# A change to a kernel

A Trainium2 kernel in raw Bass for eight cores. Each change is traced through the code before it is run; then its result is given, and at the end why.

## The inputs

The reference program's inputs, by name, type and shape, before any split over the cores:

~~~text
L0_attn_x: float32 [8, 2048, 1024]
L0_attn_fwd_a_logit: float32 [1024]
L0_attn_fwd_Wx: float32 [1024, 1024]
L0_attn_fwd_bx: float32 [1024]
L0_attn_fwd_Wgx: float32 [1024, 1024]
L0_attn_fwd_bgx: float32 [1024]
L0_attn_fwd_Wga: float32 [1024, 1024]
L0_attn_fwd_bga: float32 [1024]
L0_attn_fwd_Wo: float32 [1024, 1024]
L0_attn_fwd_bo: float32 [1024]
L0_attn_bwd_a_logit: float32 [1024]
L0_attn_bwd_Wx: float32 [1024, 1024]
L0_attn_bwd_bx: float32 [1024]
L0_attn_bwd_Wgx: float32 [1024, 1024]
L0_attn_bwd_bgx: float32 [1024]
L0_attn_bwd_Wga: float32 [1024, 1024]
L0_attn_bwd_bga: float32 [1024]
L0_attn_bwd_Wo: float32 [1024, 1024]
L0_attn_bwd_bo: float32 [1024]
L0_attn_ld_W: float32 [1024, 1024]
L0_attn_ld_b: float32 [1024]
L0_ffn_weights: float32 [1024, 1024]
L0_ffn_scale: float32 [1024]
L0_ffn_bias: float32 [1024]
~~~

## The kernel

This version passes the check below.

~~~python
import numpy as np
import concourse.bass as bass
import concourse.mybir as mybir
from concourse.bass_utils import run_bass_kernel_spmd
F32 = mybir.dt.float32
BF16 = mybir.dt.bfloat16
AF = mybir.ActivationFunctionType
ALU = mybir.AluOpType
D = 1024
S = 2048
B = 8
CH = 8
NT = 4
EPS = 1e-5
VEC_NAMES = ["af", "ab", "bxf", "bxb", "bgxf", "bgxb", "bgaf", "bgab",
             "bof", "bob"]
VCOL = {n: i * 8 for i, n in enumerate(VEC_NAMES)}
W_NAMES = ["Wxf", "Wxb", "Wgxf", "Wgxb", "Wgaf", "Wgab", "Wof", "Wob", "Wld", "Wffn"]
PLAN = []
for q in range(4):
    PLAN += [("L", 4 * q), ("L", 4 * q + 1), ("L", 4 * q + 2)]
    if q < 3:
        PLAN += [("T", 4 * q, 0), ("L", 4 * q + 3)]
        for g in range(4):
            PLAN += [("W", q + 1, 2 * g), ("T", 4 * q + g, 1), ("W", q + 1, 2 * g + 1), ("F", 4 * q + g)]
            PLAN += [("T", 4 * q + g + 1, 0)] * (g < 3)
LAST = list(range(12, 16))
PLAN += [("T", 12, None), ("L", 15), ("T", 13, None), ("F", 12), ("T", 14, None), ("F", 13), ("T", 15, None),
         ("F", 14), ("F", 15)]
PLAN_ACT = list(PLAN)
for i in range(1, len(PLAN)):
    if PLAN[i][0] == "T" and PLAN[i][1] < 12 and PLAN[i - 1][0] != "L":
        PLAN_ACT[i - 1], PLAN_ACT[i] = PLAN[i], PLAN[i - 1]
def build_program():
    nc = bass.Bass("TRN2", target_bir_lowering=False)
    x_hbm = nc.dram_tensor("x", [128, 4 * 4096], F32, kind="ExternalInput")
    xt_hbm = nc.dram_tensor("xt", [S, D], F32, kind="ExternalInput")
    rows_hbm = nc.dram_tensor("rows", [3, D], F32, kind="ExternalInput")
    w_hbm = {}
    for wn in W_NAMES:
        w_hbm[wn] = nc.dram_tensor(wn, [128, CH * D], F32, kind="ExternalInput")
    vecs_hbm = nc.dram_tensor("vecs", [128, 8 * len(VEC_NAMES)], F32, kind="ExternalInput")
    out_hbm = nc.dram_tensor("out", [S, D], F32, kind="ExternalOutput")
    A1 = nc.alloc_sbuf_tensor("A1", [128, 16384], BF16)
    A2 = nc.alloc_sbuf_tensor("A2", [128, 16384], BF16)
    A3 = nc.alloc_sbuf_tensor("A3", [128, 16384], BF16)
    A4 = nc.alloc_sbuf_tensor("A4", [128, 16384], BF16)
    A5 = nc.alloc_sbuf_tensor("A5", [128, 16384], BF16)
    SL = nc.alloc_sbuf_tensor("SL", [128, 4096], BF16)
    WO = nc.alloc_sbuf_tensor("WO", [128, 16384], BF16)
    ldb_sb = nc.alloc_sbuf_tensor("ldb_sb", [128, 1024], F32)
    unit_sb = nc.alloc_sbuf_tensor("unit_sb", [128, 128], BF16)
    wt_sb = nc.alloc_sbuf_tensor("wt_sb", [128, 512], F32)
    stat_sb = nc.alloc_sbuf_tensor("stat_sb", [128, 2 * 16 * 5], F32)
    vecs_sb = nc.alloc_sbuf_tensor("vecs_sb", [128, 8 * len(VEC_NAMES)], F32)
    dvec_sb = nc.alloc_sbuf_tensor("dvec_sb", [128, 48], F32)
    ps = nc.alloc_psum_tensor("ps", [128, 4096], F32)
    def f32v(arena, byte_off, n):
        return arena.ap()[:, byte_off // 2: byte_off // 2 + 2 * n].bitcast(F32)
    def vcol(nm, o):
        return vecs_sb[:, VCOL[nm] + o: VCOL[nm] + o + 1]
    def bank(b, n=1):
        return ps.ap()[:, b * 512:(b + n) * 512]
    def wtile(base_ap, o, k):
        return base_ap[:, o * 1024 + k * 128: o * 1024 + (k + 1) * 128]
    def slab(wn, o):
        return w_hbm[wn].ap()[:, o * 1024:(o + 1) * 1024]
    def pair(ap2):
        return ap2.rearrange("p (c t) -> p c t", c=2)
    eps_ap = dvec_sb[:, 40:41]
    xp_ap = [f32v(A5, 4096 * i, 1024) for i in range(8)]
    xg3 = A1.ap().rearrange("p (k t) -> p k t", k=CH)
    gx_ap = [f32v(A4, 0, 2048), f32v(A5, 0, 2048)]
    ga_ap = [f32v(A4, 8192, 2048), f32v(A5, 8192, 2048)]
    ab_ap = [f32v(A4, 16384, 2048), f32v(A5, 16384, 2048)]
    slab_ap = [SL.ap()[:, i * 1024:(i + 1) * 1024] for i in range(4)]
    wof, wob = WO.ap()[:, 0:8192], WO.ap()[:, 8192:16384]
    wld = A3.ap()[:, 0:8192]
    def rowslab(base, k):
        return base[:, k * 1024:(k + 1) * 1024]
    def wsg(k):
        return (A4 if k < 4 else A5).ap()[:, 12288 + (k % 4) * 1024: 12288 + (k % 4 + 1) * 1024]
    def xf(i):
        return f32v(SL, (i % 2) * 4096, 1024) if i in (2, 3) else f32v(A4, (i % 2) * 4096, 1024)
    def g2(k):
        return A5.ap()[:, k * 512:(k + 1) * 512]
    def xr(t):
        return f32v(A4, 8192 + (t % 4) * 4096, 1024)
    def x1(t):
        base = A5.ap()[:, 4096:8192] if t < 12 else A2.ap()[:, 0:4096]
        return base[:, (t % 4) * 1024:(t % 4 + 1) * 1024]
    def x1t(q):
        base = A5.ap()[:, 8192:12288] if q < 3 else A2.ap()[:, 4096:8192]
        return base.rearrange("p (k t) -> p k t", k=CH)
    def ff(t):
        if t >= 12:
            return f32v(A1, (t - 12) * 4096, 1024)
        return f32v(SL, (t % 4) * 4096, 1024) if t % 4 < 2 else f32v(A3, 8192 + (t % 4) * 4096, 1024)
    fsc_row, fbi_row = f32v(A3, 24576, 1024), f32v(A3, 28672, 1024)
    def stat(norm, t, j):
        c = (norm * 16 + t) * 5 + j
        return stat_sb[:, c:c + 1]
    def tokens(hbm, t):
        return hbm.ap()[t * 128:(t + 1) * 128, :]
    TILES = [it for it in PLAN if it[0] in ("L", "F")]
    def tile_pair(it):
        return bank(4 + 2 * (TILES.index(it) % 2), 2)
    def turn_bank(t, h):
        return bank(3) if t < 12 else bank(2 * (t % 2), 2)
    def wbank(q, o):
        return bank(o if q == 0 else (8 * q + o) % 3)
    sem = nc.alloc_semaphore
    d_vecs = sem("d_vecs")
    d_xp = [sem(f"d_xp{i}") for i in range(8)]
    d_xp0b = sem("d_xp0b")
    d_wx = [sem(f"d_wx{i}") for i in range(16)]
    d_slab = [sem(f"d_slab{i}") for i in range(4)]
    d_wo = [sem(f"d_wo{i}") for i in range(16)]
    d_wld = [sem(f"d_wld{i}") for i in range(8)]
    d_wt = sem("d_wt")
    d_xf = [sem(f"d_xf{i}") for i in range(4)]
    d_xr = [sem(f"d_xr{i}") for i in range(4)]
    d_rows = [sem(f"d_rows{i}") for i in range(3)]
    d_out = [sem(f"d_out{i}") for i in range(4)]
    d_last = [sem(f"d_last{i}") for i in range(len(LAST))]
    s_const = sem("s_const")
    s_ae = sem("s_ae")
    s_dvec = sem("s_dvec")
    s_warm = sem("s_warm")
    s_gelu = sem("s_gelu")
    s_p2 = sem("s_p2")
    s_xb = sem("s_xb")
    s_gx = sem("s_gx")
    s_ga = sem("s_ga")
    s_sig = sem("s_sig")
    s_a = sem("s_a")
    s_asq = sem("s_asq")
    s_t = sem("s_t")
    s_gxx = sem("s_gxx")
    s_xin = sem("s_xin")
    s_scan = sem("s_scan")
    s_sgn = sem("s_sgn")
    s_rows = sem("s_rows")
    s_wo = sem("s_wo")
    s_u = sem("s_u")
    s_g2 = sem("s_g2")
    s_xx = sem("s_xx")
    s_ld = sem("s_ld")
    s_r1 = sem("s_r1")
    s_sq1 = sem("s_sq1")
    s_m1 = sem("s_m1")
    s_var1 = sem("s_var1")
    s_ln1 = sem("s_ln1")
    s_rstd1 = sem("s_rstd1")
    s_x1 = sem("s_x1")
    s_unit = sem("s_unit")
    s_turn = sem("s_turn")
    s_x1t = sem("s_x1t")
    s_turn_end = sem("s_turn_end")
    s_x1t_end = sem("s_x1t_end")
    s_ff = sem("s_ff")
    s_fs = sem("s_fs")
    s_fb = sem("s_fb")
    s_rl = sem("s_rl")
    s_r2 = sem("s_r2")
    s_sq2 = sem("s_sq2")
    s_m2 = sem("s_m2")
    s_var2 = sem("s_var2")
    s_ln2 = sem("s_ln2")
    s_rstd2 = sem("s_rstd2")
    s_nm2 = sem("s_nm2")
    s_o = sem("s_o")
    s_mean_end = sem("s_mean_end")
    s_nm14 = sem("s_nm14")
    s_o14 = sem("s_o14")
    s_o_dve = sem("s_o_dve")
    def store(e, t):
        e.wait_ge(s_o, t + 1)
        e.dma_start(tokens(out_hbm, t), ff(t)).then_inc(d_out[t % 4], 16)
    def load_xf(e, i):
        if i in (2, 3):
            e.wait_ge(s_gx, 16)
            e.wait_ge(s_ga, 16)
        if i >= 4:
            e.wait_ge(s_u, 2 * i - 6 if i < 6 else 2 * i - 2)
        e.dma_start(xf(i), x_hbm.ap()[:, i * 1024:(i + 1) * 1024]).then_inc(d_xf[i if i < 4 else i % 2], 16)
    def load_xr(e, t):
        e.dma_start(xr(t), tokens(xt_hbm, t)).then_inc(d_xr[t % 4], 16)
    def sync_program(e):
        x0 = x_hbm.ap()[:, 0:1024]
        e.dma_start(xp_ap[0][:, 0:512], x0[:, 0:512]).then_inc(d_xp[0], 16)
        e.dma_start(xp_ap[0][:, 512:1024], x0[:, 512:1024]).then_inc(d_xp0b, 16)
        for j in range(1, 16):
            if j == 4:
                e.wait_ge(d_wx[5], 16)
            if j >= 8:
                e.wait_ge(s_gelu, j - 6)
            e.dma_start(xp_ap[j % 8], x_hbm.ap()[:, j * 1024:(j + 1) * 1024]).then_inc(d_xp[j % 8], 16)
        e.dma_start(ldb_sb[:], row(0)).then_inc(d_rows[0], 16)
        for n in range(16):
            if n > 0:
                e.wait_ge(s_sgn, n)
            e.dma_start(wt_sb[:], w_hbm["Wffn"].ap()[:, n * 512:(n + 1) * 512]).then_inc(d_wt, 16)
        e.wait_ge(s_scan, 15)
        for i in range(4):
            load_xf(e, i)
        load_xr(e, 0)
        e.wait_ge(d_wld[4], 16)
        for t in range(1, 4):
            load_xr(e, t)
        load_xf(e, 4)
        load_xf(e, 5)
        e.wait_ge(s_gxx, 16)
        e.dma_start(fsc_row, row(1)).then_inc(d_rows[1], 16)
        e.dma_start(fbi_row, row(2)).then_inc(d_rows[2], 16)
        for t in range(16):
            e.wait_ge(s_x1, t + 1)
            if t < 12:
                load_xr(e, t + 4)
            if t % 4 == 3:
                for i in range(t + 3, min(t + 7, 16)):
                    load_xf(e, i)
        for t, s_applied, n in ((12, s_o_dve, 1), (13, s_o_dve, 2), (15, s_o_dve, 3), (14, s_o14, 1)):
            e.wait_ge(s_applied, n)
            e.dma_start(tokens(out_hbm, t), ff(t)).then_inc(d_last[t - LAST[0]], 16)
        for i in range(len(LAST)):
            e.wait_ge(d_last[i], 16)
    def row(j):
        return bass.AP(rows_hbm, j * D, [[0, 128], [1, D]])
    def gpsimd_program(e):
        e.memset(unit_sb[:], 1.0).then_inc(s_unit, 1)
        e.wait_ge(s_unit, 1)
        e.affine_select(out=unit_sb[:], in_=unit_sb[:], pattern=[[1, 128]], compare_op=ALU.is_equal, fill=0.0,
                        base=0, channel_multiplier=-1).then_inc(s_unit, 1)
        for k in range(CH):
            e.dma_start(A4.ap()[:, k * 1024:(k + 1) * 1024], slab("Wxf", k)).then_inc(d_wx[k], 16)
        e.wait_ge(d_xp[5], 32)
        for oc in range(CH):
            e.dma_start(A4.ap()[:, 8192 + oc * 1024: 8192 + (oc + 1) * 1024], slab("Wxb", oc)
                        ).then_inc(d_wx[8 + oc], 16)
        for n in range(16):
            o = n % CH
            names = ("Wgxf", "Wgaf") if n < 8 else ("Wgxb", "Wgab")
            if n >= 2:
                e.wait_ge(s_gx, n - 1)
            e.dma_start(slab_ap[n % 2], slab(names[0], o)).then_inc(d_slab[n % 2], 16)
            if n >= 2:
                e.wait_ge(s_ga, n - 1)
            e.dma_start(slab_ap[2 + n % 2], slab(names[1], o)).then_inc(d_slab[2 + n % 2], 16)
            e.dma_start(WO.ap()[:, n * 1024:(n + 1) * 1024], slab("Wof" if n < 8 else "Wob", o)
                        ).then_inc(d_wo[n], 16)
        e.wait_ge(s_ga, 16)
        e.wait_ge(s_gxx, 12)
        for k in range(CH):
            e.dma_start(rowslab(wld, k), slab("Wld", k)).then_inc(d_wld[k], 16)
        for t in range(LAST[0]):
            store(e, t)
        for i in range(4):
            e.wait_ge(d_out[i], 48)
    def tensor_program(e):
        def fwd(q, o, k):
            return e.matmul(bank(o), A4.ap()[:, k * 1024 + o * 128: k * 1024 + (o + 1) * 128],
                            A1.ap()[:, k * 2048 + q * 512: k * 2048 + (q + 1) * 512],
                            start=k == 0, stop=k == CH - 1)
        for k in range(6):
            e.wait_ge(s_gelu, [1, 2, 3, 3, 4, 4][k])
            e.wait_ge(d_wx[k], 16)
            for o in range(CH):
                fwd(0, o, k)
        e.wait_ge(s_gelu, 5)
        for o in range(CH):
            for k in range(6, CH):
                if o == 0:
                    e.wait_ge(d_wx[k], 16)
                mm = fwd(0, o, k)
            mm.then_inc(s_p2, 1)
        for k in range(6):
            if k % 2 == 0:
                e.wait_ge(s_gelu, 6 + k // 2)
            for o in range(4):
                if k == 0:
                    e.wait_ge(s_xb, o + 1)
                fwd(1, o, k)
        e.wait_ge(s_gelu, 9)
        for o in range(4):
            for k in range(6, CH):
                mm = fwd(1, o, k)
            mm.then_inc(s_p2, 1)
        for q in range(1, 4):
            for o in range(4 if q == 1 else 0, CH):
                e.wait_ge(s_xb, 8 * (q - 1) + o + 1)
                for k in range(CH):
                    if o == 0 and k % 2 == 0:
                        e.wait_ge(s_gelu, 4 * q + k // 2 + 2)
                    mm = fwd(q, o, k)
                mm.then_inc(s_p2, 1)
        for o in range(CH):
            e.wait_ge(d_wx[8 + o], 16)
            for q in range(4):
                u = 32 + 4 * o + q
                e.wait_ge(s_xb, u - 7)
                for k in range(CH):
                    mm = e.matmul(bank(u % 8), wtile(A4.ap()[:, 8192:16384], o, k),
                                  A1.ap()[:, k * 2048 + q * 512: k * 2048 + (q + 1) * 512],
                                  start=k == 0, stop=k == CH - 1)
                mm.then_inc(s_p2, 1)
        for n in range(16):
            xb = A2 if n < CH else A3
            for g in range(2):
                if n == 0:
                    e.wait_ge(s_xb, 60 + 4 * g)
                else:
                    e.wait_ge(s_sig, 2 * (n - 1) + g + 1)
                e.wait_ge(d_slab[2 * g + n % 2], 16 * (n // 2 + 1))
                for k in range(CH):
                    for t in range(NT):
                        mm = e.matmul(bank(4 * g + t), slab_ap[2 * g + n % 2][:, k * 128:(k + 1) * 128],
                                      xb.ap()[:, k * 2048 + t * 512: k * 2048 + (t + 1) * 512],
                                      start=k == 0, stop=k == CH - 1)
                mm.then_inc(s_ga if g else s_gx, 1)
        def hcol(arena, q, k):
            return arena.ap()[:, k * 2048 + q * 512: k * 2048 + (q + 1) * 512]
        e.wait_ge(s_scan, 8)
        for o in range(CH):
            e.wait_ge(s_sig, 31 + o // 4)
            e.wait_ge(d_wo[o], 16)
            for k in range(CH):
                e.matmul(bank(o), wtile(wof, o, k), hcol(A1, 0, k), start=k == 0, stop=False)
        for o in range(CH):
            e.wait_ge(d_wo[8 + o], 16)
            for k in range(CH):
                if o == 0:
                    e.wait_ge(s_scan, 8 + k + 1)
                mm = e.matmul(bank(o), wtile(wob, o, k), hcol(A2, 0, k), start=False, stop=k == CH - 1)
            mm.then_inc(s_wo, 1)
        def pair_free(it):
            i = TILES.index(it)
            if i < 2:
                e.wait_ge(s_g2, 6 + 2 * i)
            else:
                before = TILES[i - 2]
                e.wait_ge(s_r1 if before[0] == "L" else s_fs, before[1] + 1)
        def tile_matmuls(it, lhs, rhs, k):
            for h in range(2):
                mm = e.matmul(tile_pair(it)[:, h * 512:(h + 1) * 512], lhs, rhs[:, h * 512:(h + 1) * 512],
                              start=k == 0, stop=k == CH - 1)
            return mm
        for it in PLAN:
            if it[0] == "W":
                q, o = it[1], it[2]
                e.wait_ge(s_g2, 8 * q + o - 2 if (q, o) >= (1, 3) else 3)
                for k in range(CH):
                    e.matmul(wbank(q, o), wtile(wof, o, k), hcol(A1, q, k), start=k == 0, stop=False)
                for k in range(CH):
                    mm = e.matmul(wbank(q, o), wtile(wob, o, k), hcol(A2, q, k), start=False, stop=k == CH - 1)
                mm.then_inc(s_wo, 1)
            elif it[0] == "L":
                t = it[1]
                q, c = t // 4, (t % 4) * 128
                pair_free(it)
                for k in range(CH):
                    if c == 0:
                        e.wait_ge(s_g2, 8 * q + k + 1)
                    if t == 0:
                        e.wait_ge(d_wld[k], 16)
                    mm = tile_matmuls(it, g2(k)[:, c:c + 128], rowslab(wld, k), k)
                mm.then_inc(s_ld, 1)
            elif it[0] == "T":
                t, h = it[1], it[2]
                n = 2 * t + (h or 0)
                if it == ("T", 0, 0):
                    e.wait_ge(s_unit, 2)
                    e.wait_ge(s_g2, 4)
                if h == 0 or t >= 12:
                    e.wait_ge(s_x1, t + 1)
                if 0 < n < 24:
                    e.wait_ge(s_x1t, n)
                if t in (12, 13):
                    e.wait_ge(s_g2, 32)
                    e.wait_ge(s_x1t, 24)
                if t >= 14:
                    e.wait_ge(s_x1t_end, t - 13)
                for k in range(CH) if h is None else range(4 * h, 4 * h + 4):
                    c = k if h is None else k - 4 * h
                    mm = e.matmul(turn_bank(t, h)[:, c * 128:(c + 1) * 128], x1(t)[:, k * 128:(k + 1) * 128],
                                  unit_sb[:], start=True, stop=True)
                mm.then_inc(s_turn if t < 12 else s_turn_end, 1)
            else:
                t = it[1]
                q, c = t // 4, (t % 4) * 128
                pair_free(it)
                if t < 12:
                    e.wait_ge(s_x1t, 2 * t + 2)
                else:
                    e.wait_ge(s_x1t_end, t - 11)
                if t == 0:
                    e.wait_ge(s_sgn, 16)
                for k in range(CH):
                    mm = tile_matmuls(it, x1t(q)[:, k, c:c + 128], wsg(k), k)
                mm.then_inc(s_ff, 1)
    def scalar_program(e):
        e.dma_start(vecs_sb[:], vecs_hbm.ap()).then_inc(d_vecs, 16)
        e.wait_ge(s_const, 3)
        e.activation(dvec_sb[:, 43:44], dvec_sb[:, 42:43], AF.Gelu_apprx_tanh).then_inc(s_warm, 1)
        e.wait_ge(d_xp[0], 16)
        e.activation(xg3[:, 0, 0:512], xp_ap[0][:, 0:512], AF.Gelu_apprx_tanh).then_inc(s_gelu, 1)
        e.wait_ge(d_xp0b, 16)
        e.activation(xg3[:, 1, 0:512], xp_ap[0][:, 512:1024], AF.Gelu_apprx_tanh).then_inc(s_gelu, 1)
        for j in range(1, 16):
            q, c = j // 4, 2 * (j % 4)
            e.wait_ge(d_xp[j % 8], 16 * (j // 8 + 1))
            e.activation(xg3[:, c:c + 2, q * 512:(q + 1) * 512], pair(xp_ap[j % 8]), AF.Gelu_apprx_tanh
                         ).then_inc(s_gelu, 1)
        e.wait_ge(d_vecs, 16)
        e.activation(dvec_sb[:, 0:8], vecs_sb[:, VCOL["af"]:VCOL["af"] + 8], AF.Sigmoid).then_inc(s_ae, 1)
        e.activation(dvec_sb[:, 8:16], vecs_sb[:, VCOL["ab"]:VCOL["ab"] + 8], AF.Sigmoid).then_inc(s_ae, 1)
        for n in range(16):
            o, p = n % CH, n % 2
            e.wait_ge(s_gx, n + 1)
            if n >= 2:
                e.wait_ge(s_scan, n - 1)
            e.activation(gx_ap[p], bank(0, 4), AF.Sigmoid, bias=vcol("bgxf" if n < CH else "bgxb", o)
                         ).then_inc(s_sig, 1)
            e.wait_ge(s_ga, n + 1)
            e.activation(ga_ap[p], bank(4, 4), AF.Sigmoid, bias=vcol("bgaf" if n < CH else "bgab", o)
                         ).then_inc(s_sig, 1)
            e.wait_ge(s_a, n + 1)
            e.activation(ga_ap[p], ab_ap[p], AF.Square).then_inc(s_asq, 1)
            e.wait_ge(s_asq, n + 1)
            e.activation(ga_ap[p], ga_ap[p], AF.Sqrt, bias=1.0, scale=-1.0).then_inc(s_t, 1)
        def gelu_u(q, o):
            if q > 0 and o == 0:
                e.wait_ge(s_ld, 4 * q)
            e.wait_ge(s_u, 8 * q + o + 1)
            e.activation(g2(o), wbank(q, o), AF.Gelu_apprx_tanh, bias=dvec_sb[:, 16 + o:17 + o]
                         ).then_inc(s_g2, 1)
        def turned(t, h):
            e.wait_ge(s_turn, 2 * t + h + 1)
            if h == 0 and t >= 4:
                e.wait_ge(s_ff, t - 3)
            e.activation(x1t(t // 4)[:, 4 * h:4 * h + 4, (t % 4) * 128:(t % 4 + 1) * 128],
                         turn_bank(t, h).rearrange("p (k t) -> p k t", k=4), AF.Identity).then_inc(s_x1t, 1)
        def turned_end(t):
            e.wait_ge(s_turn_end, t - 11)
            e.activation(x1t(3)[:, :, (t % 4) * 128:(t % 4 + 1) * 128],
                         turn_bank(t, None).rearrange("p (k t) -> p k t", k=CH), AF.Identity).then_inc(s_x1t_end, 1)
        def square1(t):
            e.wait_ge(s_r1, t + 1)
            if 4 <= t < 12:
                e.wait_ge(s_sq2, t - 3)
            if t >= 12:
                e.wait_ge(s_wo, 32)
            e.activation(x1(t), xr(t), AF.Square, scale=1.0 / 32, accum_out=stat(0, t, 1)).then_inc(s_sq1, 1)
        def rstd1(t):
            e.wait_ge(s_var1, t + 1)
            e.activation(stat(0, t, 4), stat(0, t, 3), AF.Ln, bias=eps_ap, scale=-1.0).then_inc(s_ln1, 1)
            e.wait_ge(s_ln1, t + 1)
            e.activation(stat(0, t, 4), stat(0, t, 4), AF.Exp, scale=-0.5).then_inc(s_rstd1, 1)
        def relu(t):
            e.wait_ge(s_fb, t + 1)
            e.activation(ff(t), ff(t), AF.Relu).then_inc(s_rl, 1)
        def square2(t):
            e.wait_ge(s_r2, t + 1)
            e.activation(x1(t), ff(t), AF.Square, bias=dvec_sb[:, 41:42], scale=1.0 / 32,
                         accum_out=stat(1, t, 1)).then_inc(s_sq2, 1)
        def rstd2(t):
            e.wait_ge(s_var2, t + 1)
            e.activation(stat(1, t, 4), stat(1, t, 3), AF.Ln, bias=eps_ap, scale=-1.0).then_inc(s_ln2, 1)
            e.wait_ge(s_ln2, t + 1)
            e.activation(stat(1, t, 4), stat(1, t, 4), AF.Exp, scale=-0.5).then_inc(s_rstd2, 1)
        def apply2(t):
            if t == 14:
                e.wait_ge(s_nm14, 1)
            else:
                e.wait_ge(s_nm2, t + 1)
            e.activation(ff(t), ff(t), AF.Identity, bias=stat(1, t, 2), scale=stat(1, t, 4)
                         ).then_inc(s_o14 if t == 14 else s_o, 1)
        for o in range(CH):
            gelu_u(0, o)
        owed = None
        for it in PLAN_ACT:
            t = it[1]
            if it[0] == "W":
                q, o = it[1], it[2]
                gelu_u(q, o)
                if owed is not None:
                    square2(owed)
                    owed = None
                if o == 7:
                    for i in range(4 * q - 4, 4 * q - 1):
                        rstd2(i)
            elif it[0] == "T":
                if t < 12:
                    turned(t, it[2])
            elif it[0] == "L":
                if t == 15:
                    turned_end(13)
                square1(t)
                if owed is not None:
                    square2(owed)
                    owed = None
                if t == 14:
                    turned_end(12)
                if t >= 4 and t % 4 < 2 and t != 13:
                    apply2(t - 3)
                rstd1(t)
                if t >= 4 and t % 4 == 2:
                    rstd2(t - 3)
                if t in (7, 11):
                    apply2(t - 4)
            elif t not in LAST:
                if t % 4 == 3:
                    apply2(t - 3)
                relu(t)
                owed = t
        apply2(10)
        turned_end(14)
        relu(12)
        apply2(11)
        turned_end(15)
        relu(13)
        square2(12)
        relu(14)
        square2(13)
        rstd2(12)
        relu(15)
        rstd2(13)
        square2(14)
        square2(15)
        rstd2(14)
        rstd2(15)
        apply2(14)
    def vector_program(e):
        e.memset(eps_ap, EPS).then_inc(s_const, 1)
        e.memset(dvec_sb[:, 41:42], -100.0 / 32).then_inc(s_const, 1)
        e.memset(dvec_sb[:, 42:43], 0.0).then_inc(s_const, 1)
        e.wait_ge(d_vecs, 16)
        e.tensor_add(dvec_sb[:, 16:24], vecs_sb[:, VCOL["bof"]:VCOL["bof"] + 8],
                     vecs_sb[:, VCOL["bob"]:VCOL["bob"] + 8]).then_inc(s_dvec, 1)
        e.wait_ge(s_dvec, 1)
        e.tensor_scalar_mul(dvec_sb[:, 16:24], dvec_sb[:, 16:24], 0.5).then_inc(s_dvec, 1)
        e.wait_ge(s_dvec, 2)
        e.wait_ge(s_const, 3)
        for u in range(64):
            if u < 32:
                xb, q, o, bias = A2, u // 8, u % 8, "bxf"
            else:
                xb, q, o, bias = A3, u % 4, (u - 32) // 4, "bxb"
            e.wait_ge(s_p2, u + 1)
            e.tensor_scalar_add(xb.ap()[:, o * 2048 + q * 512: o * 2048 + (q + 1) * 512], bank(u % 8),
                                vcol(bias, o)).then_inc(s_xb, 1)
        e.wait_ge(s_xb, 64)
        e.wait_ge(s_ae, 2)
        for n in range(16):
            d, o, p = n // CH, n % CH, n % 2
            e.wait_ge(s_sig, 2 * n + 2)
            if n >= 2:
                e.wait_ge(s_scan, n - 1)
            e.tensor_single_scalar(ab_ap[p], ga_ap[p], dvec_sb[:, 8 * d + o: 8 * d + o + 1], ALU.mult
                                   ).then_inc(s_a, 1)
            e.tensor_mul(gx_ap[p], gx_ap[p], (A2 if d == 0 else A3).ap()[:, o * 2048:(o + 1) * 2048]
                         ).then_inc(s_gxx, 1)
            e.wait_ge(d_wt, 16 * (n + 1))
            e.tensor_scalar(wsg(n // 2)[:, (n % 2) * 512:(n % 2 + 1) * 512], wt_sb[:], 0.0, 0.5,
                            ALU.is_ge, ALU.subtract).then_inc(s_sgn, 1)
            e.wait_ge(s_gxx, n + 1)
            e.wait_ge(s_t, n + 1)
            e.tensor_mul(gx_ap[p], gx_ap[p], ga_ap[p]).then_inc(s_xin, 1)
            e.wait_ge(s_xin, n + 1)
            hv = (A1 if d == 0 else A2).ap()[:, o * 2048:(o + 1) * 2048]
            if d == 0:
                e.tensor_tensor_scan(hv, ab_ap[p], gx_ap[p], 0.0, ALU.mult, ALU.add).then_inc(s_scan, 1)
            else:
                e.tensor_tensor_scan(hv[:, ::-1], ab_ap[p][:, ::-1], gx_ap[p][:, ::-1], 0.0,
                                     ALU.mult, ALU.add).then_inc(s_scan, 1)
        def mix(q, o):
            i = 4 * q + o // 2
            e.wait_ge(s_wo, 8 * q + o + 1)
            e.wait_ge(d_xf[i if i < 4 else i % 2], 16 if i < 4 else 16 * (i // 2))
            b = wbank(q, o)
            e.scalar_tensor_tensor(b, b, 0.5, xf(i)[:, (o % 2) * 512:(o % 2 + 1) * 512], ALU.mult, ALU.add
                                   ).then_inc(s_u, 1)
        def residual(t):
            e.wait_ge(d_xr[t % 4], 16 * (t // 4 + 1))
            e.scalar_tensor_tensor(xr(t), xr(t), 2.0, ldb_sb[:], ALU.mult, ALU.add).then_inc(s_xx, 1)
        def res1(t):
            e.wait_ge(s_xx, t + 1)
            e.wait_ge(s_ld, t + 1)
            e.scalar_tensor_tensor(xr(t), tile_pair(("L", t)), 1.0, xr(t), ALU.mult, ALU.add,
                                   accum_out=stat(0, t, 0)).then_inc(s_r1, 1)
        def mean1(t):
            e.wait_ge(s_r1, t + 1)
            e.tensor_scalar_mul(stat(0, t, 2), stat(0, t, 0), 1.0 / D).then_inc(s_m1, 1)
        def var1(t):
            e.wait_ge(s_sq1, t + 1)
            e.wait_ge(s_m1, t + 1)
            e.scalar_tensor_tensor(stat(0, t, 3), stat(0, t, 2), stat(0, t, 2), stat(0, t, 1),
                                   ALU.mult, ALU.subtract).then_inc(s_var1, 1)
        def apply1(t):
            e.wait_ge(s_rstd1, t + 1)
            e.tensor_scalar(x1(t), xr(t), stat(0, t, 2), stat(0, t, 4), ALU.subtract, ALU.mult).then_inc(s_x1, 1)
        def scaled(t):
            e.wait_ge(s_ff, t + 1)
            if 4 <= t < 12:
                e.wait_ge(d_out[t % 4], 16 * (t // 4))
            e.tensor_tensor(ff(t), tile_pair(("F", t)), fsc_row, ALU.mult).then_inc(s_fs, 1)
        def biased(t):
            e.wait_ge(s_fs, t + 1)
            e.tensor_tensor(ff(t), ff(t), fbi_row, ALU.add).then_inc(s_fb, 1)
        def res2(t):
            e.wait_ge(s_rl, t + 1)
            e.scalar_tensor_tensor(ff(t), ff(t), 200.0, x1(t), ALU.min, ALU.add, accum_out=stat(1, t, 0)
                                   ).then_inc(s_r2, 1)
        def mean2(t):
            e.wait_ge(s_r2, t + 1)
            e.tensor_scalar(stat(1, t, 2), stat(1, t, 0), 1.0 / D, -100.0, ALU.mult, ALU.add).then_inc(s_m2, 1)
            if t in (12, 13, 15):
                e.wait_ge(s_m2, t + 1)
                e.tensor_scalar_mul(stat(1, t, 0), stat(1, t, 0), 1.0 / D).then_inc(s_mean_end, 1)
        def var2(t):
            e.wait_ge(s_sq2, t + 1)
            e.wait_ge(s_m2, t + 1)
            e.scalar_tensor_tensor(stat(1, t, 3), stat(1, t, 2), stat(1, t, 2), stat(1, t, 1),
                                   ALU.mult, ALU.subtract).then_inc(s_var2, 1)
        def nmean2(t):
            e.wait_ge(s_rstd2, t + 1)
            e.scalar_tensor_tensor(stat(1, t, 2), stat(1, t, 0), -1.0 / D, stat(1, t, 4), ALU.mult, ALU.mult
                                   ).then_inc(s_nm2, 1)
        def rows_ready():
            e.wait_ge(d_rows[1], 16)
            e.tensor_scalar_mul(fsc_row, fsc_row, 2.0).then_inc(s_rows, 1)
            e.wait_ge(d_rows[2], 16)
            e.tensor_scalar_add(fbi_row, fbi_row, 100.0).then_inc(s_rows, 1)
            e.wait_ge(s_rows, 2)
        for o in range(CH):
            mix(0, o)
        e.wait_ge(d_rows[0], 16)
        residual(0)
        owed = None
        for it in PLAN:
            t = it[1]
            if it[0] == "W":
                q, o = it[1], it[2]
                mix(q, o)
                if owed is not None:
                    res2(owed)
                    mean2(owed)
                    owed = None
                if o % 2 == 1:
                    residual(4 * q + o // 2)
                if o == 7:
                    for i in range(4 * q - 4, 4 * q - 1):
                        var2(i)
            elif it[0] == "L":
                res1(t)
                if t % 4 > 0:
                    apply1(t - 1)
                if owed is not None:
                    res2(owed)
                    mean2(owed)
                    owed = None
                if t >= 4 and t % 4 == 1:
                    var2(t - 2)
                mean1(t)
                if t < 3:
                    residual(t + 1)
                var1(t)
                if t % 4 == 3:
                    if t >= 4:
                        nmean2(t - 4)
                    apply1(t)
                if t == 3:
                    rows_ready()
            elif it[0] == "F" and t not in LAST:
                scaled(t)
                if t % 4 == 3:
                    for i in range(t - 3, t):
                        nmean2(i)
                biased(t)
                owed = t
        def apply2(t, n):
            e.wait_ge(s_rstd2, t + 1)
            e.wait_ge(s_mean_end, n)
            e.tensor_scalar(ff(t), ff(t), stat(1, t, 0), stat(1, t, 4), ALU.subtract, ALU.mult).then_inc(s_o_dve, 1)
        scaled(12)
        biased(12)
        scaled(13)
        biased(13)
        res2(12)
        mean2(12)
        scaled(14)
        biased(14)
        var2(12)
        res2(13)
        mean2(13)
        scaled(15)
        biased(15)
        var2(13)
        res2(14)
        mean2(14)
        res2(15)
        mean2(15)
        apply2(12, 1)
        var2(14)
        apply2(13, 2)
        var2(15)
        e.wait_ge(s_rstd2, 15)
        e.scalar_tensor_tensor(stat(1, 14, 2), stat(1, 14, 0), -1.0 / D, stat(1, 14, 4), ALU.mult, ALU.mult
                               ).then_inc(s_nm14, 1)
        apply2(15, 3)
    with nc.Block() as block:
        @block.tensor
        def _(e):
            tensor_program(e)
        @block.vector
        def _(e):
            vector_program(e)
        @block.scalar
        def _(e):
            scalar_program(e)
        @block.sync
        def _(e):
            sync_program(e)
        @block.gpsimd
        def _(e):
            gpsimd_program(e)
    nc.finalize()
    return nc
_NC_CACHE = {}
def _blocked(w):
    return np.ascontiguousarray(
        w.reshape(8, 128, 8, 128).transpose(1, 2, 0, 3).reshape(128, 8192))
def _by_rows(w):
    return np.ascontiguousarray(w.reshape(8, 128, 1024).transpose(1, 0, 2).reshape(128, 8192))
def kernel(L0_attn_x, L0_attn_fwd_a_logit, L0_attn_fwd_Wx, L0_attn_fwd_bx,
           L0_attn_fwd_Wgx, L0_attn_fwd_bgx, L0_attn_fwd_Wga, L0_attn_fwd_bga,
           L0_attn_fwd_Wo, L0_attn_fwd_bo, L0_attn_bwd_a_logit, L0_attn_bwd_Wx,
           L0_attn_bwd_bx, L0_attn_bwd_Wgx, L0_attn_bwd_bgx, L0_attn_bwd_Wga,
           L0_attn_bwd_bga, L0_attn_bwd_Wo, L0_attn_bwd_bo, L0_attn_ld_W,
           L0_attn_ld_b, L0_ffn_weights, L0_ffn_scale, L0_ffn_bias):
    x = np.asarray(L0_attn_x, dtype=np.float32)
    assert x.shape == (B, S, D)
    if "nc" not in _NC_CACHE:
        _NC_CACHE["nc"] = build_program()
    nc = _NC_CACHE["nc"]
    wmap = {
        "Wxf": _by_rows(np.asarray(L0_attn_fwd_Wx, np.float32)),
        "Wxb": _blocked(np.asarray(L0_attn_bwd_Wx, np.float32)),
        "Wgxf": _blocked(np.asarray(L0_attn_fwd_Wgx, np.float32)),
        "Wgxb": _blocked(np.asarray(L0_attn_bwd_Wgx, np.float32)),
        "Wgaf": _blocked(np.asarray(L0_attn_fwd_Wga, np.float32)),
        "Wgab": _blocked(np.asarray(L0_attn_bwd_Wga, np.float32)),
        "Wof": _blocked(np.asarray(L0_attn_fwd_Wo, np.float32)),
        "Wob": _blocked(np.asarray(L0_attn_bwd_Wo, np.float32)),
        "Wld": _by_rows(np.asarray(L0_attn_ld_W, np.float32)),
        "Wffn": _by_rows(np.ascontiguousarray(np.asarray(L0_ffn_weights, np.float32).T)),
    }
    vecs = np.zeros((128, 8 * len(VEC_NAMES)), np.float32)
    rows = np.stack([np.asarray(v, np.float32) for v in (L0_attn_ld_b, L0_ffn_scale, L0_ffn_bias)])
    vv = {
        "af": L0_attn_fwd_a_logit, "ab": L0_attn_bwd_a_logit,
        "bxf": L0_attn_fwd_bx, "bxb": L0_attn_bwd_bx,
        "bgxf": L0_attn_fwd_bgx, "bgxb": L0_attn_bwd_bgx,
        "bgaf": L0_attn_fwd_bga, "bgab": L0_attn_bwd_bga,
        "bof": L0_attn_fwd_bo, "bob": L0_attn_bwd_bo,
    }
    for nm, v in vv.items():
        vecs[:, VCOL[nm]:VCOL[nm] + 8] = np.asarray(v, np.float32).reshape(8, 128).T
    in_maps = []
    for b in range(B):
        m = {"x": np.ascontiguousarray(x[b].reshape(4, 512, 8, 128).transpose(3, 0, 2, 1).reshape(128, 16384)),
             "xt": x[b], "rows": rows, "vecs": vecs}
        m.update(wmap)
        in_maps.append(m)
    res = run_bass_kernel_spmd(nc, in_maps, core_ids=list(range(B)))
    out = np.empty((B, S, D), np.float32)
    for b in range(B):
        out[b] = np.asarray(res.results[b]["out"]).reshape(S, D)
    return out
~~~

## The check

Each version is built for the chip and then run in the instruction-level simulator with its race detector on. The run must end, and the outputs must be finite and agree with the reference within bounds. A version can fail by a data race, a semaphore race, a deadlock, NaN or inf, wrong values, a read of memory that it has not written, or a refusal by the build. The simulator fills memory that was never written with NaN and refuses most reads of bytes that still belong to an earlier tile.

## Change 1, to the kernel above

~~~diff
--- before.py
+++ after.py
@@ -31,6 +31,7 @@
 for i in range(1, len(PLAN)):
     if PLAN[i][0] == "T" and PLAN[i][1] < 12 and PLAN[i - 1][0] != "L":
         PLAN_ACT[i - 1], PLAN_ACT[i] = PLAN[i], PLAN[i - 1]
+XORD = [(0, 0), (1, 0), (0, 1), (0, 2), (0, 3), (1, 1), (1, 2), (1, 3)] + [(q, c) for q in (2, 3) for c in range(4)]
 def build_program():
     nc = bass.Bass("TRN2", target_bir_lowering=False)
     x_hbm = nc.dram_tensor("x", [128, 4 * 4096], F32, kind="ExternalInput")
@@ -76,6 +77,10 @@
     slab_ap = [SL.ap()[:, i * 1024:(i + 1) * 1024] for i in range(4)]
     wof, wob = WO.ap()[:, 0:8192], WO.ap()[:, 8192:16384]
     wld = A3.ap()[:, 0:8192]
+    def part(q, o):
+        return f32v(WO, (8 * q + o) * 2048, 512)
+    def wst(k):
+        return f32v(A3, k * 4096, 1024)
     def rowslab(base, k):
         return base[:, k * 1024:(k + 1) * 1024]
     def wsg(k):
@@ -128,6 +133,10 @@
     s_dvec = sem("s_dvec")
     s_warm = sem("s_warm")
     s_gelu = sem("s_gelu")
+    s_wx = sem("s_wx")
+    s_part = sem("s_part")
+    s_part_dve = sem("s_part_dve")
+    s_part_act = sem("s_part_act")
     s_p2 = sem("s_p2")
     s_xb = sem("s_xb")
     s_gx = sem("s_gx")
@@ -187,15 +196,26 @@
     def load_xr(e, t):
         e.dma_start(xr(t), tokens(xt_hbm, t)).then_inc(d_xr[t % 4], 16)
     def sync_program(e):
+        def load_x(j):
+            q, c = XORD[j]
+            n = 4 * q + c
+            e.dma_start(xp_ap[j % 8], x_hbm.ap()[:, n * 1024:(n + 1) * 1024]).then_inc(d_xp[j % 8], 16)
+        def load_wx(k):
+            e.dma_start(wst(k), slab("Wxf", k)).then_inc(d_wx[k], 16)
         x0 = x_hbm.ap()[:, 0:1024]
         e.dma_start(xp_ap[0][:, 0:512], x0[:, 0:512]).then_inc(d_xp[0], 16)
+        load_wx(0)
         e.dma_start(xp_ap[0][:, 512:1024], x0[:, 512:1024]).then_inc(d_xp0b, 16)
-        for j in range(1, 16):
-            if j == 4:
-                e.wait_ge(d_wx[5], 16)
+        load_wx(1)
+        load_x(1)
+        for j in range(2, 5):
+            load_wx(2 * j - 2)
+            load_x(j)
+            load_wx(2 * j - 1)
+        for j in range(5, 16):
             if j >= 8:
                 e.wait_ge(s_gelu, j - 6)
-            e.dma_start(xp_ap[j % 8], x_hbm.ap()[:, j * 1024:(j + 1) * 1024]).then_inc(d_xp[j % 8], 16)
+            load_x(j)
         e.dma_start(ldb_sb[:], row(0)).then_inc(d_rows[0], 16)
         for n in range(16):
             if n > 0:
@@ -232,8 +252,6 @@
         e.wait_ge(s_unit, 1)
         e.affine_select(out=unit_sb[:], in_=unit_sb[:], pattern=[[1, 128]], compare_op=ALU.is_equal, fill=0.0,
                         base=0, channel_multiplier=-1).then_inc(s_unit, 1)
-        for k in range(CH):
-            e.dma_start(A4.ap()[:, k * 1024:(k + 1) * 1024], slab("Wxf", k)).then_inc(d_wx[k], 16)
         e.wait_ge(d_xp[5], 32)
         for oc in range(CH):
             e.dma_start(A4.ap()[:, 8192 + oc * 1024: 8192 + (oc + 1) * 1024], slab("Wxb", oc)
@@ -261,33 +279,50 @@
         def fwd(q, o, k):
             return e.matmul(bank(o), A4.ap()[:, k * 1024 + o * 128: k * 1024 + (o + 1) * 128],
                             A1.ap()[:, k * 2048 + q * 512: k * 2048 + (q + 1) * 512],
-                            start=k == 0, stop=k == CH - 1)
-        for k in range(6):
-            e.wait_ge(s_gelu, [1, 2, 3, 3, 4, 4][k])
-            e.wait_ge(d_wx[k], 16)
+                            start=k == 0 or (k == 2 and q < 2), stop=k == CH - 1 or (k == 1 and q < 2))
+        def part_out(n, o):
+            e.wait_ge(s_part_act if o % 2 else s_part_dve, 4 * n + o // 2 + 1)
+        for k in range(2):
+            e.wait_ge(s_gelu, k + 1)
+            e.wait_ge(s_wx, k + 1)
             for o in range(CH):
+                mm = fwd(0, o, k)
+                if k == 1:
+                    mm.then_inc(s_part, 1)
+        e.wait_ge(s_gelu, 3)
+        for o in range(CH):
+            part_out(0, o)
+            fwd(1, o, 0)
+            fwd(1, o, 1).then_inc(s_part, 1)
+        for k in range(2, 6):
+            e.wait_ge(s_gelu, 3 + k // 2)
+            e.wait_ge(s_wx, k + 1)
+            for o in range(CH):
+                if k == 2:
+                    part_out(1, o)
                 fwd(0, o, k)
-        e.wait_ge(s_gelu, 5)
+        e.wait_ge(s_gelu, 6)
         for o in range(CH):
             for k in range(6, CH):
                 if o == 0:
-                    e.wait_ge(d_wx[k], 16)
+                    e.wait_ge(s_wx, k + 1)
                 mm = fwd(0, o, k)
             mm.then_inc(s_p2, 1)
-        for k in range(6):
-            if k % 2 == 0:
-                e.wait_ge(s_gelu, 6 + k // 2)
+        for k in range(2, 6):
+            e.wait_ge(s_gelu, 6 + k // 2)
             for o in range(4):
-                if k == 0:
+                if k == 2:
                     e.wait_ge(s_xb, o + 1)
                 fwd(1, o, k)
         e.wait_ge(s_gelu, 9)
-        for o in range(4):
-            for k in range(6, CH):
+        for o in range(CH):
+            if o >= 4:
+                e.wait_ge(s_xb, o + 1)
+            for k in range(6 if o < 4 else 2, CH):
                 mm = fwd(1, o, k)
             mm.then_inc(s_p2, 1)
-        for q in range(1, 4):
-            for o in range(4 if q == 1 else 0, CH):
+        for q in range(2, 4):
+            for o in range(CH):
                 e.wait_ge(s_xb, 8 * (q - 1) + o + 1)
                 for k in range(CH):
                     if o == 0 and k % 2 == 0:
@@ -407,7 +442,11 @@
         e.wait_ge(d_xp0b, 16)
         e.activation(xg3[:, 1, 0:512], xp_ap[0][:, 512:1024], AF.Gelu_apprx_tanh).then_inc(s_gelu, 1)
         for j in range(1, 16):
-            q, c = j // 4, 2 * (j % 4)
+            if j in (2, 3):
+                for o in range(1, CH, 2):
+                    e.wait_ge(s_part, 8 * (j - 2) + o + 1)
+                    e.activation(part(j - 2, o), bank(o), AF.Identity).then_inc(s_part_act, 1)
+            q, c = XORD[j][0], 2 * XORD[j][1]
             e.wait_ge(d_xp[j % 8], 16 * (j // 8 + 1))
             e.activation(xg3[:, c:c + 2, q * 512:(q + 1) * 512], pair(xp_ap[j % 8]), AF.Gelu_apprx_tanh
                          ).then_inc(s_gelu, 1)
@@ -534,6 +573,23 @@
         e.memset(eps_ap, EPS).then_inc(s_const, 1)
         e.memset(dvec_sb[:, 41:42], -100.0 / 32).then_inc(s_const, 1)
         e.memset(dvec_sb[:, 42:43], 0.0).then_inc(s_const, 1)
+        def cast(k):
+            e.wait_ge(d_wx[k], 16)
+            e.tensor_copy(A4.ap()[:, k * 1024:(k + 1) * 1024], wst(k)).then_inc(s_wx, 1)
+        def part_away(q, o):
+            e.wait_ge(s_part, 8 * q + o + 1)
+            e.tensor_copy(part(q, o), bank(o)).then_inc(s_part_dve, 1)
+        for k in range(3):
+            cast(k)
+        for o in range(0, CH, 2):
+            part_away(0, o)
+        part_away(1, 0)
+        part_away(1, 2)
+        cast(3)
+        part_away(1, 4)
+        part_away(1, 6)
+        for k in range(4, CH):
+            cast(k)
         e.wait_ge(d_vecs, 16)
         e.tensor_add(dvec_sb[:, 16:24], vecs_sb[:, VCOL["bof"]:VCOL["bof"] + 8],
                      vecs_sb[:, VCOL["bob"]:VCOL["bob"] + 8]).then_inc(s_dvec, 1)
@@ -541,14 +597,20 @@
         e.tensor_scalar_mul(dvec_sb[:, 16:24], dvec_sb[:, 16:24], 0.5).then_inc(s_dvec, 1)
         e.wait_ge(s_dvec, 2)
         e.wait_ge(s_const, 3)
+        e.wait_ge(s_wx, CH)
+        e.wait_ge(s_part_dve, 8)
+        e.wait_ge(s_part_act, 8)
         for u in range(64):
             if u < 32:
                 xb, q, o, bias = A2, u // 8, u % 8, "bxf"
             else:
                 xb, q, o, bias = A3, u % 4, (u - 32) // 4, "bxb"
             e.wait_ge(s_p2, u + 1)
-            e.tensor_scalar_add(xb.ap()[:, o * 2048 + q * 512: o * 2048 + (q + 1) * 512], bank(u % 8),
-                                vcol(bias, o)).then_inc(s_xb, 1)
+            xq = xb.ap()[:, o * 2048 + q * 512: o * 2048 + (q + 1) * 512]
+            if u < 16:
+                e.scalar_tensor_tensor(xq, bank(u % 8), vcol(bias, o), part(q, o), ALU.add, ALU.add).then_inc(s_xb, 1)
+            else:
+                e.tensor_scalar_add(xq, bank(u % 8), vcol(bias, o)).then_inc(s_xb, 1)
         e.wait_ge(s_xb, 64)
         e.wait_ge(s_ae, 2)
         for n in range(16):
~~~

### Trace

1. The diff, hunk by hunk.
- `XORD`: a new order of the sixteen x chunks, with (1,0) second.
- `part(q, o)`: fp32 views over WO. `wst(k)`: fp32 views over A3.
- New semaphores `s_wx`, `s_part`, `s_part_dve`, `s_part_act`.
- `sync_program`: Wxf slabs now load as fp32 into `wst`, interleaved with x; the wait on `d_wx[5]` goes.
- `gpsimd_program`: the eight Wxf loads into A4 go.
- `tensor_program`: k=0,1 for q=0 and q=1 form separate groups in banks 0 to 7, marked by `s_part`; later groups start at k=2.
- `scalar_program`: odd banks are copied to `part` before j=2 and j=3; gelu destinations follow `XORD`.
- `vector_program`: `cast(k)` from A3 to A4, `part_away` for even banks, three waits, and a three-operand add for u<16.

2. Operand legality. Wxf in DRAM is F32 and `wst` is F32, so the sync DMA does not cast; the Trainium skill's DMA page ties casts to GpSimd, and none is asked of sync. `cast` is a VectorE copy within SBUF. `part_away` reads one bank of 512 fp32 and writes SBUF. The u<16 add has one PSUM tensor, one SBUF tensor and a [P,1] scalar, which respects one PSUM tensor input. These are legal.

3. Do the new views fit? `wst(7)` starts at byte 28672 and ends at 32768, the end of A3's row of 16384 bf16. `part(1,7)` starts at 15*2048 = 30720 and ends at 32768, the end of WO. Both fit without new space.

4. Are the gelu counts right under `XORD`? The first half-chunk brings `s_gelu` to 1, the second to 2, and chunk j to j+2. Chunk 1 is (1,0), so count 3 covers q=1, k=0,1. Counts 4, 5, 6 cover q=0, k=2,3; 4,5; 6,7. PE waits `3 + k // 2`: k=2 gives 4, k=4 gives 5, then 6. For q=1, `6 + k // 2` gives 7 and 8, then 9, matching j=5, 6, 7. For q=2 the old `4 * q + k // 2 + 2` gives 10 for k=0, which is j=8, (2,0). All agree. x buffer reuse: load j=8 waits 2, which covers both halves of chunk 0; load j=13 waits 7, chunk 5 read. This closes.

5. Can a bank be overwritten before its partial sum is copied? `part_out(0, o)` waits `o // 2 + 1` on the even or odd counter. VectorE copies 0,2,4,6 in order, ScalarE 1,3,5,7, so count o//2+1 means bank o is copied. For n=1 the target is 5 to 8; VectorE's `part_away(1, 0)` makes 5 and `part_away(1, 6)` makes 8. At k=2 `fwd(0, o, 2)` carries start, which clears that bank's bits only, as the Trainium skill's PSUM page states. For q=1, o=4..7 run k=2..7 after `s_xb` o+1, starting at k=2. Sums are complete: `part` holds k=0,1, the bank holds k=2..7.

6. Deadlock? VectorE does casts 0 to 2, then needs `s_part` 1, 3, 5, 7. PE needs `s_gelu` 2 and `s_wx` 2 for those. ScalarE has done gelu chunk 1 (count 3) before its first odd copies. PE's second round needs count 3 and `part_out(0, o)`, both reachable. ScalarE's gelu j=2 follows the first odd copies, j=3 the second, and PE's k=2 needs count 4 and `s_wx` 3, reached by then. `cast(3)` sits after `part_away(1, 2)`, whose `s_part` 11 needs no later cast. No cycle appears. The sync loads j<8 and Wxf wait for nothing.

7. A3 and A4 lifetimes. A3 is next written at u=32, after VectorE's `e.wait_ge(s_wx, CH)`. A4 columns 0:8192 are written by `cast` and read after `s_wx`; Wxb goes to 8192 and up. Nothing overlaps. The three waits also cover `part` writes by both engines before u=0.

8. WO lifetime. Who else writes WO, and when? On gpsimd, after `e.wait_ge(d_xp[5], 32)` and the eight Wxb DMAs, the loop n=0..15 issues `e.dma_start(WO.ap()[:, n * 1024:(n + 1) * 1024], slab("Wof"...))`. Its waits are `if n >= 2: e.wait_ge(s_gx, n - 1)` and the same on `s_ga`. For n=0 and n=1 there is no wait here. WO[:, 0:1024] is bytes 0 to 2047, exactly `part(0, 0)`; n=1 is `part(0, 1)`.

9. Does the `d_xp[5]` wait order those writes after the reads? Count 32 is load j=13, issued after `s_gelu` 7, that is after gelu chunk 5. ScalarE by then has passed its copies for j=2 and j=3, and the second needed PE past `part_out(0, o)`; so the writes of `part(0, 0)` and `part(0, 1)` are before the DMA. The reads are VectorE's adds at u=0 and u=1, which wait `s_p2` 1 and 2 and so need all of q=0's k=2..7, casts to `s_wx` 8 and gelu count 6. ScalarE's gelu chunks 4 and 5 wait only on `d_xp`, never on `s_p2` or `s_xb`. Loads j=8 to 13 wait only on `s_gelu`. So nothing on the path to the DMA contains u=0.

10. Does anything between those points close it? The Wxb DMAs ahead carry no wait, and the Trainium skill's DMA page says DMAs through the same queue are not ordered in their writes; a completion semaphore is needed. gpsimd waits on no completion there. The DMA write of WO columns 0:2048 and VectorE's fp32 reads of the same bytes are therefore unordered.

11. From n=2 on, `s_gx` n-1 requires PE's n=0 gate group, which waited `s_xb` 60, after u=15. `part(0, 2)` to `part(1, 7)` are safe; only the first two slots are exposed.

12. Weighing. The exposed pair is definite in the ordering graph: the DMAs for n=0,1 into WO against the u=0,1 adds. If the weights landed early, values would also be wrong, but the missing order comes first for a race detector. No other fault was found. The forecast is a data race in SBUF.

Verdict before the run: it fails with a data race (chance of passing: 8 in 100).

### Result

The version failed with a data race.

~~~text
RaceCondition: Single-core race (core 0)
WRITE(WO) without proper synchronization with prior op READ(WO) which is DVE instruction #22, but this WRITE is only synchronized with DVE instructions through #10. The current op is SDMA packets on SWDGE queue 0 (qPoolDynamic) engines 0,1,2,3,4,5,6,7,8,9,10,11,12,13,14,15 (#10 on engine 0).
Prior Instruction I-3147 : DVE TensorScalarPtr out=[dt.bfloat16@A2_set:[[16384, 128], [1, 512]]] in=[dt.float32@ps_set:[[4096, 128], [1, 512]], dt.float32@vecs_sb_set+16:[[80, 128], [1, 1]], dt.float32@WO_set:[[8192, 128], [1, 512]]] op0=AluOpType.add reverse0=False op1=AluOpType.add reverse1=False apply_transpose=False is_tensor_scalar_addr=False is_scalar_tensor_tensor=True is_tensor_tensor_scan=False negate_second_output=False  update:S[s_xb]++1
Current Instruction I-4726 :  PL DMACopy out=[dt.bfloat16@WO_set:[[16384, 128], [1, 1024]]] in=[dt.float32@Wof_set:[[8192, 128], [1, 1024]]] queue=qPoolDynamic mode=Copy oob_is_err=True cce_op=AluOpType.bypass single_packet=False ant_dge_precooked=False  update:S[d_wo0]+=16
~~~

## Trying a fix

Steps 8 to 10 found it: DVE #22 is the u=0 add reading `part(0, 0)`, and the `d_wo0` DMA overwrites those bytes. DVE #10 is `part_away(0, 6)`. A count of `s_xb` is missing, also for n=1 against u=1; waiting at the WO write leaves slab loads free.

~~~diff
--- before.py
+++ after.py
@@ -266,4 +266,6 @@
                 e.wait_ge(s_ga, n - 1)
             e.dma_start(slab_ap[2 + n % 2], slab(names[1], o)).then_inc(d_slab[2 + n % 2], 16)
+            if n < 2:
+                e.wait_ge(s_xb, n + 1)
             e.dma_start(WO.ap()[:, n * 1024:(n + 1) * 1024], slab("Wof" if n < 8 else "Wob", o)
                         ).then_inc(d_wo[n], 16)
~~~

`s_xb` 1 and 2 are raised by the adds at u=0 and u=1, after `s_part_dve` 8 and `s_part_act` 8, so both reads and writes of the two slots precede the DMAs. Those adds need x loads, casts and PE's q=0 groups, none of which needs gpsimd's later work, so no cycle arises. From n=2 the chain through `s_gx` and `s_xb` 60 holds. A second fault hidden behind the first is the remaining risk. Chance of passing: 93 in 100.

The patched version passed the check.

The pass confirms the two waits, taken together; the patched version was not run on a chip. They cure the fault by placing each of the two loads after the add that reads its slot. "leaves slab loads free" holds for n=0: the n=1 slab loads are issued behind the n=0 wait, so some overlap is given up. One `s_xb` wait for 2 before the n=0 WO load would also order both slots.

## Why change 1 failed

The deciding rule, from the code and message: a buffer given a new early reader needs its later writer, if another engine issues it, to be ordered after that read, by a wait on it or by a chain of waits that contains it. Before change 1 nothing read WO before Wof landed, so the unguarded loads were harmless. On a chip the engines are synchronised only by semaphores, as the Trainium skill's overview says, so an early load could replace partial sums by weights (not run).

The trace in hindsight. Steps 8 to 10 decided it: they found the WO loads for n = 0 and 1 unguarded and followed `d_xp[5]` back to a gelu count that contains no `s_xb`. The message confirms the pair for n = 0; it does not name n = 1, and the patched version orders that load too.

Steps 6 and 11 hold. The sync loads for j<8 and the Wxf loads wait for nothing, and from n = 2 on the path through `s_gx` reaches `s_xb` 60, so two waits were enough.

To carry over. When a change parks temporary data in a buffer that a later load fills, check that the waits ahead of the load on its issuing engine, in the first trips of its loop too, place it after the last read of the temporary data, directly or through a chain.
